# A change to a kernel

A Trainium2 kernel in Tile for eight cores. Each change is traced through the code before it is run; then its result is given, and at the end why.

## The inputs

From the reference program:

~~~python
kernel_name = 'mk_xattn_ffn_d1_seqx_r2_272f84'
~~~

The reference program's inputs, by name, type and shape, before any split over the cores:

~~~text
x: bfloat16 [2, 1024, 2048]
ctx_4096: bfloat16 [2, 2048, 2048]
L0_xattn_x1_scale: bfloat16 [1]
L0_xattn_x1_zp: bfloat16 [1]
L0_xattn_x2_scale: bfloat16 [1]
L0_xattn_x2_zp: bfloat16 [1]
L0_ffn_W_base: bfloat16 [2048, 2048]
L0_ffn_b_base: bfloat16 [2048]
L0_ffn_W_router: bfloat16 [8, 2048]
L0_ffn_lora_A: bfloat16 [8, 16, 2048]
L0_ffn_lora_B: bfloat16 [8, 2048, 16]
~~~

## The kernel

This version passes the check below.

~~~python
from contextlib import ExitStack
import concourse.bass as bass
import concourse.tile as tile
from concourse import mybir
from concourse.masks import make_identity
from concourse.libnrt import PhysicalAddress, get_dma_mask_from_physical, logical_to_physical_core_id
BF = mybir.dt.bfloat16
FP16 = mybir.dt.float16
F32 = mybir.dt.float32
U32 = mybir.dt.uint32
OP = mybir.AluOpType
AF = mybir.ActivationFunctionType
ET = mybir.EngineType
def input_shard_spec():
    return {
        "x": ("core_a", ("core_b", "hbm"), None),
        "ctx_4096": ("core_a", None, None),
        "L0_ffn_lora_A": (None, None, ("core_a", "core_b", "hbm")),
        "L0_ffn_W_router": (None, ("core_a", "core_b", "hbm")),
    }
def kernel(tc, ins, outs):
    nc = tc.nc
    x = ins["x"][:].flatten_outer_dims()
    ctx = ins["ctx_4096"][:].flatten_outer_dims()
    W = ins["L0_ffn_W_base"][:]
    bvec = ins["L0_ffn_b_base"][:]
    Wr = ins["L0_ffn_W_router"][:]
    lA = ins["L0_ffn_lora_A"][:].rearrange("e r d -> (e r) d")
    lB = ins["L0_ffn_lora_B"][:]
    out = outs[0][:].flatten_outer_dims()
    outv = out.rearrange("(r t p) d -> t p r d", r=8, t=2)
    NK = 16
    groups = [list(range(8))]
    def after(a, b):
        tc.add_manual_dep(
            a.ins,
            b.ins.name,
            mybir.DependencyInfo(mybir.DependencyClass.Sync, mybir.DependencyReason.DATA),
            reason="order",
        )
    with (
        tc.sbuf_pool(name="big", bufs=1) as big,
        tc.sbuf_pool(name="sm", bufs=1) as sm,
        tc.psum_pool(name="ps", bufs=8) as psp,
        tc.manual_schedule(engines={ET.PE, ET.DVE, ET.Activation, ET.Pool, ET.SP}),
    ):
        xs = [sm.tile([128, 2048], BF, name=f"xs{t}") for t in range(2)]
        brow = sm.tile([128, 512], BF, name="brow")
        onesb = sm.tile([128, 128], BF, name="onesb")
        nc.vector.memset(onesb[:], 1.0)
        qs = sm.tile([128, 4], BF, name="qs")
        qn = ("L0_xattn_x1_scale", "L0_xattn_x2_scale", "L0_xattn_x1_zp", "L0_xattn_x2_zp")
        for c in range(4):
            (nc.scalar if c % 2 else nc.sync).dma_start(
                out=xs[0][:, 512 * c : 512 * c + 512], in_=x[0:128, 512 * c : 512 * c + 512]
            )
        def load_q(i, eng):
            eng.dma_start(out=qs[:, i : i + 1], in_=ins[qn[i]][:].partition_broadcast(128))
        nc.gpsimd.dma_start(out=brow[0:128:32, :], in_=bvec.rearrange("(a b) -> a b", a=4))
        load_q(0, nc.gpsimd)
        load_q(1, nc.gpsimd)
        load_q(2, nc.scalar)
        ctxs = [big.tile([128, 2, 2048], BF, name=f"ctx{p}") for p in range(8)]
        ctx_loads = []
        def load_ctx(k):
            ctx_loads.append(nc.sync.dma_start(out=ctxs[k // 2][:, k % 2, :], in_=ctx[128 * k : 128 * k + 128, :]))
        load_ctx(0)
        load_q(3, nc.sync)
        nc.sync.dma_start(out=xs[1][:], in_=x[128:256, :])
        pid = nc.sync.partition_id()
        Wn = big.tile([128, 2, 2048], BF, name="Wn")
        def load_w(ob):
            n = 32 if ob else 64
            for i in range(128 // n):
                nc.sync.dma_start(
                    out=Wn[n * i : n * i + n, ob, :], in_=W[bass.ds(pid * n + 1024 * ob + 8 * n * i, n), :]
                )
        lBn = sm.tile([128, 2, 8, 16], BF, name="lBn")
        lAn = sm.tile([128, 256], BF, name="lAn")
        Wrn = sm.tile([8, 256], BF, name="Wrn")
        load_ctx(1)
        load_w(0)
        load_w(1)
        load_ctx(2)
        load_ctx(3)
        lb = [(0, 0), (0, 1), (1, 0), (1, 1), (1, 2), (1, 3)]
        for k in range(4, 10):
            load_ctx(k)
            ob, i = lb[k - 4]
            n = 32 if ob else 64
            nc.sync.dma_start(
                out=lBn[n * i : n * i + n, ob],
                in_=lB[:, bass.ds(pid * n + 1024 * ob + 8 * n * i, n), :].rearrange("e o r -> o e r"),
            )
        nc.sync.dma_start(out=lAn[:], in_=lA)
        nc.sync.dma_start(out=Wrn[:], in_=Wr)
        for k in range(10, NK):
            load_ctx(k)
        bias = sm.tile([128, 2048], BF, name="bias")
        identb = sm.tile([128, 128], BF, name="identb")
        ident16 = sm.tile([128, 128], FP16, name="ident16")
        iota8 = sm.tile([128, 8], F32, name="iota8")
        mhalf = sm.tile([128, 1], F32, name="mhalf")
        sh = sm.tile([128, 4], F32, name="sh")
        st1 = sm.tile([128, 21], F32, name="st1b")
        warm = sm.tile([128, 1], F32, name="warm")
        nc.gpsimd.memset(mhalf[:], -0.5)
        nc.scalar.activation(warm[:], mhalf[:], AF.Identity, bias=mhalf[:], scale=1.0)
        make_identity(nc, ident16[:])
        nc.gpsimd.tensor_copy(identb[:], ident16[:])
        nc.gpsimd.memset(st1[:, 18:19], 512.0)
        for e in range(8):
            nc.gpsimd.memset(iota8[:, e : e + 1], float(e))
        sc = sm.tile([128, 4], F32, name="sc")
        inv = sm.tile([128, 2], F32, name="inv")
        zo = sm.tile([128, 2], F32, name="zo")
        nzo = sm.tile([128, 2], F32, name="nzo")
        s12 = sm.tile([128, 1], F32, name="s12")
        nsz = sm.tile([128, 1], F32, name="nsz")
        ssq = sm.tile([128, 1], F32, name="ssq")
        def scalars():
            nc.vector.tensor_copy(sc[:, 0:2], qs[:, 0:2])
            nc.vector.tensor_scalar(zo[:, 0:1], qs[:, 2:3], 1024.0, None, OP.add)
            nc.vector.reciprocal(inv[:], sc[:, 0:2])
            nc.vector.tensor_scalar(zo[:, 1:2], qs[:, 3:4], 1024.0, None, OP.add)
            nc.vector.tensor_scalar(nzo[:], zo[:], -1.0, None, OP.mult)
            nc.vector.tensor_tensor(s12[:], sc[:, 0:1], sc[:, 1:2], OP.mult)
            nc.vector.tensor_tensor(nsz[:], s12[:], nzo[:, 1:2], OP.mult)
        xqT = [sm.tile([128, NK, 128], FP16, name=f"xqT{t}") for t in range(2)]
        x1 = [sm.tile([128, 2048], F32, name=f"x1_{t}") for t in range(2)]
        xq = [sm.tile([128, 2048], FP16, name=f"xq{t}") for t in range(2)]
        st = [sm.tile([128, 4, 6], F32, name=f"st{t}") for t in range(4)]
        mv = [sm.tile([128, 2], F32, name=f"mv{t}") for t in range(4)]
        ve = [sm.tile([128, 1], F32, name=f"ve{t}") for t in range(4)]
        rs = [sm.tile([128, 1], F32, name=f"rs{t}") for t in range(4)]
        nm = [sm.tile([128, 1], F32, name=f"nm{t}") for t in range(4)]
        B = [sm.tile([128, 1], F32, name=f"B{t}") for t in range(2)]
        def x_bn(t, c):
            dst = st1[:, 6 * c : 6 * c + 6] if t else st[0][:, c, :]
            nc.vector.bn_stats(dst, xs[t][:, 512 * c : 512 * c + 512])
        def x1_part_act():
            src = xs[1][:, 1536:2048]
            junk = x1[1][:, 0:512]
            nc.scalar.activation(sh[:, 0:1], src[:, 0:1], AF.Identity, scale=-1.0)
            nc.scalar.activation(junk, src, AF.Identity, bias=sh[:, 0:1], scale=1.0, accum_out=sh[:, 1:2])
            nc.scalar.activation(junk, src, AF.Square, bias=sh[:, 0:1], scale=1.0, accum_out=sh[:, 2:3])
        def x1_part_stats():
            nc.vector.scalar_tensor_tensor(sh[:, 3:4], sh[:, 1:2], 1.0 / 512, sh[:, 1:2], OP.mult, OP.mult)
            nc.vector.scalar_tensor_tensor(st1[:, 19:20], sh[:, 1:2], 1.0 / 512, sh[:, 0:1], OP.mult, OP.subtract)
            nc.vector.tensor_tensor(st1[:, 20:21], sh[:, 2:3], sh[:, 3:4], OP.subtract)
        def rstd(i):
            nc.vector.bn_aggr(mv[i][:], st1[:] if i == 1 else st[i][:])
            if i < 2:
                nc.vector.tensor_scalar(ve[i][:], mv[i][:, 1:2], 1e-5, ssq[:], OP.add, OP.mult)
            else:
                nc.vector.tensor_scalar(ve[i][:], mv[i][:, 1:2], 1e-5, None, OP.add)
            nc.gpsimd.tensor_tensor(rs[i][:], ve[i][:], mhalf[:], OP.pow)
        def x_b(t):
            nc.vector.scalar_tensor_tensor(B[t][:], mv[t][:, 0:1], rs[t][:], zo[:, 0:1], OP.mult, OP.subtract)
        def x_q(t, k0, n):
            sl = slice(128 * k0, 128 * (k0 + n))
            nc.vector.tensor_scalar(xq[t][:, sl], xs[t][:, sl], rs[t][:], B[t][:], OP.mult, OP.subtract)
            nc.vector.tensor_scalar(xq[t][:, sl], xq[t][:, sl], 1024.0, 1279.0, OP.max, OP.min)
        def tr(src, k0, n):
            pt = psp.tile([128, n, 128], FP16, name="ps", tag="ps")
            for k in range(n):
                nc.tensor.transpose(pt[:, k, :], src[:, 128 * (k0 + k) : 128 * (k0 + k) + 128], ident16[:])
            return pt
        def trh(dst, src, ident, ks):
            for k in ks:
                for h in range(2):
                    p = slice(64 * h, 64 * h + 64)
                    nc.tensor.transpose(dst[h][:, k, :], src[p, 128 * k : 128 * k + 128], ident[p, p])
        def halfbanks(dtype):
            return [psp.tile([128, NK, 64], dtype, name="ps", tag="ps") for _ in range(2)]
        def x_ev(t, k0, n, pt, eng="a"):
            pt = pt[:, :, :]
            if eng == "v":
                nc.vector.tensor_scalar(xqT[t][:, k0 : k0 + n, :], pt, nzo[:, 0:1], None, OP.add)
                return
            nc.scalar.activation(xqT[t][:, k0 : k0 + n, :], pt, AF.Identity, bias=nzo[:, 0:1], scale=1.0)
        def x_tr(t, k0, n, eng="a"):
            x_ev(t, k0, n, tr(xq[t], k0, n), eng)
        rsum = [sm.tile([128, 1], F32, name=f"rsum{t}") for t in range(2)]
        corr = [sm.tile([128, 1], F32, name=f"corr{t}") for t in range(2)]
        def xc_rowsum(t):
            nc.scalar.activation(
                x1[t][:].bitcast(FP16)[:, 0:2048], xq[t][:], AF.Identity, bias=nzo[:, 0:1], scale=1.0, accum_out=rsum[t][:]
            )
        def xc_add(t):
            nc.vector.tensor_tensor(corr[t][:], rsum[t][:], nsz[:], OP.mult)
            if t:
                nc.scalar.activation(x1[t][:], xs[t][:], AF.Identity, bias=corr[t][:], scale=1.0)
            else:
                nc.vector.tensor_scalar(x1[t][:], xs[t][:], corr[t][:], None, OP.add)
        WTm = big.tile([128, 4, 17, 64], BF, name="WTm")
        ATm = sm.tile([128, 2, 136], BF, name="ATm")
        WTa = [big.tile([128, 8, 17 * 64], BF, name=f"WTa{j}") for j in range(4)]
        ATa = sm.tile([128, 8, 2 * 136], BF, name="ATa")
        def w_tr(ob, gs=(0, 1)):
            pts = []
            for g in gs:
                pt = psp.tile([128, 8, 2, 64], BF, name="ps", tag="ps")
                for kk in range(8):
                    k = 8 * g + kk
                    nc.tensor.transpose(
                        pt[:, kk].rearrange("p j i -> p (j i)"), Wn[:, ob, 128 * k : 128 * k + 128], identb[:]
                    )
                pts.append(pt)
            return pts
        def w_ev(ob, g, pt):
            nc.scalar.copy(
                WTm[:, 2 * ob : 2 * ob + 2, 8 * g : 8 * g + 8, :].rearrange("p j k i -> p k j i"), pt[:]
            )
        def prep_lora():
            pt = psp.tile([128, 1024], BF, name="ps", tag="ps")
            for ob in range(2):
                nc.tensor.transpose(
                    pt[:, 128 * ob : 128 * ob + 128], lBn[:, ob].rearrange("p e r -> p (e r)"), identb[:]
                )
            for kk in range(2):
                nc.tensor.transpose(pt[:, 256 + 128 * kk : 384 + 128 * kk], lAn[:, 128 * kk : 128 * kk + 128], identb[:])
                nc.tensor.transpose(
                    pt[:, 512 + 8 * kk : 520 + 8 * kk], Wrn[:, 128 * kk : 128 * kk + 128], identb[0:8, 0:8]
                )
            nc.scalar.copy(WTm[:, :, 16, :], pt[:, 0:256].rearrange("p (j i) -> p j i", j=4))
            nc.scalar.copy(ATm[:, :, 0:128], pt[:, 256:512].rearrange("p (k e) -> p k e", k=2))
            nc.scalar.copy(ATm[:, :, 128:136], pt[:, 512:528].rearrange("p (k e) -> p k e", k=2))
        def cq(k):
            src = ctxs[k // 2][:, k % 2, :]
            return src, src.bitcast(FP16)
        def cq1(k, eng):
            src, q = cq(k)
            for e, sl in eng:
                if e == "a":
                    nc.scalar.activation(q[:, sl], src[:, sl], AF.Identity, bias=zo[:, 1:2], scale=inv[:, 1:2])
                elif e == "p":
                    nc.gpsimd.tensor_scalar(q[:, sl], src[:, sl], inv[:, 1:2], zo[:, 1:2], OP.mult, OP.add)
                else:
                    nc.vector.tensor_scalar(q[:, sl], src[:, sl], inv[:, 1:2], zo[:, 1:2], OP.mult, OP.add)
        lo, hi, al = slice(0, 1024), slice(1024, 2048), slice(0, 2048)
        def cq2(k, sl=al):
            _, q = cq(k)
            nc.vector.tensor_scalar(q[:, sl], q[:, sl], 1024.0, 1279.0, OP.max, OP.min)
        pat = [[], []]
        def mm(t, k, c):
            nc.tensor.matmul(
                pat[t][c][:],
                xqT[t][:, k, :],
                cq(k)[1][:, 512 * c : 512 * c + 512],
                start=(k == 0),
                stop=(k == NK - 1),
            )
        def attn(t, k):
            for c in range(4 - t):
                if k == 0:
                    pat[t].append(psp.tile([128, 512], F32, name="ps", tag="ps"))
                mm(t, k, c)
        pb = [psp.tile([128, 512], F32, name="ps", tag="ps") for _ in range(4)]
        for c in range(4):
            p = slice(32 * c, 32 * c + 1)
            nc.tensor.matmul(pb[c][:], onesb[p, :], brow[p, :], start=True, stop=True)
        for c in range(4):
            nc.scalar.copy(bias[:, 512 * c : 512 * c + 512], pb[c][:])
        pw = psp.tile([128, 512], F32, name="ps", tag="ps")
        def warm_pe(n):
            for i in range(n):
                nc.tensor.matmul(pw[:], xs[0][:, 1024:1152], xs[0][:, 1024:1536], start=True, stop=True)
        warm_pe(8)
        x_bn(0, 0)
        x_bn(0, 1)
        x_bn(0, 2)
        x_bn(0, 3)
        nc.vector.tensor_tensor(ssq[:], qs[:, 0:1], qs[:, 0:1], OP.mult)
        rstd(0)
        scalars()
        cq1(0, [("a", lo), ("p", hi)])
        x_b(0)
        x_q(0, 0, 4)
        p0 = tr(xq[0], 0, 1)
        p1 = tr(xq[0], 1, 3)
        cq2(0, lo)
        x_ev(0, 0, 1, p0, "v")
        x1_part_act()
        x_ev(0, 1, 3, p1)
        cq2(0, hi)
        attn(0, 0)
        x_bn(1, 0)
        x_bn(1, 1)
        x1_part_stats()
        x_bn(1, 2)
        cq1(1, [("a", lo), ("p", hi)])
        w0 = w_tr(0)
        w_ev(0, 0, w0[0])
        w_ev(0, 1, w0[1])
        rstd(1)
        cq2(1, lo)
        cq2(1, hi)
        attn(0, 1)
        x_b(1)
        x_q(1, 0, 4)
        w10 = w_tr(1, [0])
        p0 = tr(xq[1], 0, 1)
        x_ev(1, 0, 1, p0, "v")
        p1 = tr(xq[1], 1, 3)
        x_ev(1, 1, 3, p1, "v")
        w11 = w_tr(1, [1])
        cq1(2, [("v", lo), ("p", hi)])
        cq2(2, lo)
        cq2(2, hi)
        cq1(3, [("v", al)])
        cq2(3)
        x_q(0, 4, 4)
        w_ev(1, 0, w10[0])
        w_ev(1, 1, w11[0])
        attn(1, 0)
        attn(1, 1)
        def quant(g, second=(("a", al),), one=(("p", al),)):
            if one:
                cq1(g, one)
            cq1(g + 1, second)
            if g == 4:
                x_ev(1, 4, 4, p14)
            cq2(g)
            if g == 4:
                x_q(0, 8, 8)
            cq1(g + 2, [("v", al)])
            cq2(g + 1)
            cq2(g + 2)
        attn(0, 2)
        attn(1, 2)
        x_q(1, 4, 4)
        mm(0, 3, 0)
        mm(0, 3, 1)
        p04 = tr(xq[0], 4, 4)
        mm(0, 3, 2)
        mm(0, 3, 3)
        attn(1, 3)
        cq1(4, [("p", lo), ("a", hi)])
        x_ev(0, 4, 4, p04)
        p14 = tr(xq[1], 4, 4)
        quant(4, [("p", hi), ("a", lo)], ())
        stack = ExitStack()
        cc = stack.enter_context(
            tc.collective(replica_groups=groups, shared_outs=[ATa[:], *[w[:] for w in WTa]], sems=5)
        )
        attn(0, 4)
        attn(1, 4)
        x_tr(0, 8, 8)
        x_q(1, 8, 8)
        quant(7)
        attn(0, 5)
        attn(0, 6)
        x_tr(1, 8, 8)
        attn(1, 5)
        xc_rowsum(0)
        quant(10)
        xc_rowsum(1)
        xc_add(0)
        def bdiff(j, a, b):
            n = 64 if j < 2 else 32
            u, v = WTm[:, j, 8 * a : 8 * a + 8, 0:n], WTm[:, j, 8 * b : 8 * b + 8, 0:n]
            nc.gpsimd.tensor_tensor(u, u, v, OP.subtract)
        bdiff(1, 0, 1)
        k1 = 6
        for k in range(7, 13):
            while k1 < 0.75 * k + 0.1:
                attn(1, k1)
                k1 += 1
            attn(0, k)
            if k == 9:
                prep_lora()
                quant(13)
                xc_add(1)
        if True:
            for i, (dst, src) in enumerate(
                [(WTa[1][:], WTm[:, 1].rearrange("p k i -> p (k i)"))]
                + [(ATa[:], ATm[:].rearrange("p a b -> p (a b)"))]
                + [(WTa[j][:], WTm[:, j].rearrange("p k i -> p (k i)")) for j in (2, 3, 0)]
            ):
                if i >= 2:
                    bdiff(*((2, 1, 0), (3, 0, 1), (0, 1, 0))[i - 2])
                inc = cc.remote_dma_broadcast_einops(dst, src, remote_sem=cc.sems[i], repeat="R p f -> S p R f")
                if i == 0:
                    after(cc.last_trigger, ctx_loads[11])
                cc.wait_inc(cc.sems[i], inc, acquire=[dst])
            stack.close()
        xfT = [sm.tile([128, NK, 128], FP16, name=f"xfT{t}", tag=f"xqT{t}") for t in range(2)]
        xf = [sm.tile([128, 2048], FP16, name=f"xf{t}", tag=f"xs{t}") for t in range(2)]
        hwT = [sm.tile([128, 128], BF, name=f"hwT{t}") for t in range(2)]
        def ln2_ev(t, c):
            sl = slice(512 * c, 512 * c + 512)
            nc.vector.scalar_tensor_tensor(x1[t][:, sl], pat[t][c][:], s12[:], x1[t][:, sl], OP.mult, OP.add)
            nc.vector.bn_stats(st[2 + t][:, c, :], x1[t][:, sl])
        def ln2_xf(t):
            nc.vector.scalar_tensor_tensor(nm[2 + t][:], mv[2 + t][:, 0:1], -1.0, rs[2 + t][:], OP.mult, OP.mult)
            nc.vector.tensor_scalar(xf[t][:, 0:1024], x1[t][:, 0:1024], rs[2 + t][:], nm[2 + t][:], OP.mult, OP.add)
            nc.scalar.activation(
                xf[t][:, 1024:2048], x1[t][:, 1024:2048], AF.Identity, bias=nm[2 + t][:], scale=rs[2 + t][:]
            )
        def ln2_tr(t, both_act=False):
            pt = halfbanks(FP16)
            trh(pt, xf[t], ident16, range(NK))
            if both_act:
                nc.scalar.copy(xfT[t][:, :, 0:64], pt[0][:])
            else:
                nc.vector.tensor_copy(xfT[t][:, :, 0:64], pt[0][:])
            nc.scalar.copy(xfT[t][:, :, 64:128], pt[1][:])
        def addbias(t, j=None):
            sl = slice(0, 2048) if j is None else slice(512 * j, 512 * j + 512)
            nc.gpsimd.tensor_tensor(x1[t][:, sl], x1[t][:, sl], bias[:, sl], OP.add)
        ph = [None, None]
        def lora_h(t, ks):
            if 0 in ks:
                ph[t] = psp.tile([128, 136], F32, name="ps", tag="ps")
            for k in ks:
                nc.tensor.matmul(
                    ph[t][:],
                    xfT[t][:, k, :],
                    ATa[:, k // 2, 136 * (k % 2) : 136 * (k % 2) + 136],
                    start=(k == 0),
                    stop=(k == NK - 1),
                )
        def small(n, t, shape, dt=F32):
            return sm.tile(shape, dt, name=f"{n}_{t}")
        hw = [sm.tile([128, 8, 16], BF, name=f"hw{t}") for t in range(2)]
        def router(t, mid=None):
            lg = small("lg", t, [128, 8])
            nc.vector.tensor_copy(lg[:], ph[t][:, 128:136])
            mx = small("mx", t, [128, 8])
            nc.vector.max(mx[:], lg[:])
            ix = small("ix", t, [128, 8], U32)
            d = small("d", t, [128, 1])
            nc.vector.tensor_tensor(d[:], mx[:, 1:2], mx[:, 0:1], OP.subtract)
            e = small("e", t, [128, 1])
            nc.scalar.activation(e[:], d[:], AF.Exp)
            nc.vector.max_index(ix[:], mx[:], lg[:])
            ixf = small("ixf", t, [128, 2])
            nc.vector.tensor_copy(ixf[:], ix[:, 0:2])
            den = small("den", t, [128, 1])
            nc.vector.tensor_scalar(den[:], e[:], 1.0, 0.5, OP.add, OP.mult)
            p0 = small("p0", t, [128, 1])
            nc.vector.reciprocal(p0[:], den[:])
            p1 = small("p1", t, [128, 1])
            nc.vector.tensor_tensor(p1[:], p0[:], e[:], OP.mult)
            if mid:
                mid()
            w0 = small("w0", t, [128, 8])
            nc.vector.tensor_scalar(w0[:], iota8[:], ixf[:, 0:1], p0[:], OP.is_equal, OP.mult)
            w1 = small("w1", t, [128, 8])
            nc.vector.tensor_scalar(w1[:], iota8[:], ixf[:, 1:2], p1[:], OP.is_equal, OP.mult)
            w = small("ws", t, [128, 8])
            nc.vector.tensor_tensor(w[:], w0[:], w1[:], OP.add)
            nc.vector.tensor_tensor(
                hw[t][:],
                ph[t][:, 0:128].rearrange("p (e r) -> p e r", e=8),
                w[:].unsqueeze(2).to_broadcast([128, 8, 16]),
                OP.mult,
            )
        def hw_t(t, copy=nc.scalar.copy):
            pt = psp.tile([128, 128], BF, name="ps", tag="ps")
            nc.tensor.transpose(pt[:], hw[t][:].rearrange("p e r -> p (e r)"), identb[:])
            copy(hwT[t][:], pt[:])
        osb = [sm.tile([128, 2048], BF, name=f"osb{t}", tag=f"xq{t}") for t in range(2)]
        comb = [sm.tile([128, 8, 128], FP16, name="comb0")[:]]
        lo8, hi8 = slice(0, 8), slice(8, 16)
        def acomb(eng, i, a, b, op):
            eng.tensor_tensor(comb[i], xfT[a[0]][:, a[1], :], xfT[b[0]][:, b[1], :], op)
        def wcols(j, k0, n, u=None):
            v = WTa[j][:, :, 64 * k0 : 64 * (k0 + n)]
            if u is None:
                return v
            return v.rearrange("p r (k i) -> p r k i", i=64)[:, :, :, 32 * u : 32 * u + 32]
        def bcomb(eng, dst, a, u=None, k0=0, n=8):
            n = 1 if dst[1] == 2 else n
            o = wcols(dst[0], 8 * dst[1] + k0, n, u)
            eng.tensor_tensor(o, o, wcols(a[0], 8 * a[1] + k0, n, u), OP.add)
        def bank(u=None):
            return psp.tile([128, 512 if u is None else 256], F32, name="ps", tag="ps")
        def wk(j, k, u):
            c = 64 * k if u is None else 64 * k + 32 * u
            return WTa[j][:, :, c : c + (64 if u is None else 32)]
        def prod(ps, lhs, k0, j, h, u=None, ks=range(8), start=True, stop=False):
            for k in ks:
                nc.tensor.matmul(
                    ps[:], lhs[:, k0 + k, :], wk(j, 8 * h + k, u), start=start and k == 0, stop=stop and k == 7
                )
        def lora(ps, t, j, u=None):
            nc.tensor.matmul(ps[:], hwT[t][:], wk(j, 16, u), start=False, stop=True)
        def cols(j, u=None, h=None):
            c, w = (512 * j, 512) if u is None else (512 * j + 256 * u, 256)
            return slice(c, c + w) if h is None else slice(c + 256 * h, c + 256 * h + 256)
        def upd(t, j, src, op, u=None):
            v = x1[t][:, cols(j, u)]
            nc.vector.tensor_tensor(v, v, src[:], op)
        def padd(t, j, src, u=None):
            v = x1[t][:, cols(j, u)]
            nc.gpsimd.tensor_tensor(v, v, src, OP.add)
        def outp(ps, t, j, u=None, h=None):
            sl = cols(j, u, h)
            src = ps[:] if h is None else ps[:, 256 * h : 256 * h + 256]
            nc.vector.tensor_tensor(osb[t][:, sl], src, x1[t][:, sl], OP.add)
        order = [(0, 1280, 256), (0, 512, 512), (0, 1536, 512), (1, 1024, 256)]
        order += [(1, 0, 256), (1, 256, 256), (0, 0, 256), (0, 256, 256), (1, 512, 256), (1, 768, 256)]
        order += [(1, 1280, 256), (0, 1024, 256), (1, 1536, 256), (1, 1792, 256)]
        flat = [c[:].rearrange("p a b -> p (a b)") for c in ctxs]
        recv = []
        n512, room = 0, 4096 * sum(w == 512 for _, _, w in order)
        for t, o, w in order:
            at = room if w == 256 else 4096 * n512
            recv.append(flat[at // 4096][:, at % 4096 : at % 4096 + 8 * w].rearrange("p (r f) -> p r f", r=8))
            if w == 256:
                room += 2048
            else:
                n512 += 1
        def send(cc, i):
            t, o, w = order[i]
            mine = osb[t][:, o : o + w]
            total = 3 * 16 + 4 * 8
            for arm in tc.SwitchCoreId([ET.Pool, ET.SP], n=256):
                rank = arm.logical % 8
                if rank:
                    dst = logical_to_physical_core_id(arm.logical - rank, arm.node_id_4)
                    mask = get_dma_mask_from_physical(arm.pa.phys, dst)
                    pd = PhysicalAddress.from_phys(dst, node_id=arm.node_id_4)
                    cc.remote_dma(
                        recv[i][:, rank, :],
                        mine,
                        remote_sem=cc.sems[i],
                        pid=pd.pnc,
                        routing_id=pd.rid,
                        dma_engine_mask=mask,
                    )
                else:
                    if i == 0:
                        cc.wait_entry_barrier(synchronizes=[recv[0]])
                    own = {0: (1, 0), 1: ()}.get(i, (i,))
                    for t_, o_, w_ in [order[n] for n in own]:
                        nc.sync.dma_start(
                            out=outv[t_][:, 0, o_ : o_ + w_], in_=osb[t_][:, o_ : o_ + w_]
                        )
                    cc.wait_inc(cc.sems[i], total, acquire=[recv[i]])
                    nc.sync.dma_start(out=outv[t][:, 1:8, o : o + w], in_=recv[i][:, 1:8, :])
        def halves(ps, t, j, i):
            for h in range(2):
                outp(ps, t, j, h=h)
                send(cc, i + h)
        while k1 < 12:
            attn(1, k1)
            k1 += 1
        for c in range(4):
            for k in range(13, 16):
                mm(0, k, c)
            ln2_ev(0, c)
        rstd(2)
        ln2_xf(0)
        while k1 < 13:
            attn(1, k1)
            k1 += 1
        for c in range(3):
            for k in range(13, 16):
                mm(1, k, c)
        pat[1].append(psp.tile([128, 512], F32, name="ps", tag="ps"))
        for k in range(NK):
            mm(1, k, 3)
            if k == 11:
                ln2_tr(0)
        pool, dve = nc.gpsimd, nc.vector
        acomb(pool, 0, (0, lo8), (0, hi8), OP.add)
        lora_h(0, range(16))
        m3 = bank()
        prod(m3, xfT[0], 0, 1, 0, stop=True)
        for c in range(4):
            ln2_ev(1, c)
        for j in (1, 2, 3):
            addbias(0, j)
        rstd(3)
        router(0, lambda: ln2_xf(1))
        upd(0, 1, m3, OP.add)
        upd(1, 1, m3, OP.add)
        m5 = bank()
        prod(m5, comb[0], 0, 1, 1)
        g2 = bank(1)
        prod(g2, xfT[0], 0, 2, 0, 1)
        prod(g2, xfT[0], 8, 2, 1, 1, start=False)
        g3 = bank(1)
        prod(g3, xfT[0], 0, 3, 0, 1)
        ln2_tr(1, True)
        hw_t(0, nc.vector.tensor_copy)
        prod(g3, xfT[0], 8, 3, 1, 1, start=False)
        lora(m5, 0, 1)
        lora(g2, 0, 2, 1)
        lora(g3, 0, 3, 1)
        n3 = bank(0)
        prod(n3, xfT[0], 0, 3, 0, 0, stop=True)
        for t in range(2):
            cc2 = sm.tile([128, 2, 8, 128], FP16, name=f"comb12_{t}", tag=f"xs{t}")
            comb += [cc2[:, 0], cc2[:, 1]]
        outp(m5, 0, 1)
        outp(g2, 0, 2, 1)
        outp(g3, 0, 3, 1)
        upd(0, 0, m5, OP.subtract)
        acomb(dve, 1, (1, lo8), (1, hi8), OP.add)
        upd(0, 3, n3, OP.add, 0)
        lora_h(1, range(16))
        n5 = bank(0)
        prod(n5, comb[0], 0, 3, 1, 0)
        lora(n5, 0, 3, 0)
        addbias(1, 2)
        addbias(1, 1)
        acomb(pool, 4, (0, hi8), (1, hi8), OP.subtract)
        stack = ExitStack()
        cc = stack.enter_context(tc.collective(replica_groups=groups, shared_outs=recv, sems=len(order)))
        send(cc, 0)
        acomb(pool, 3, (1, lo8), (0, lo8), OP.subtract)
        send(cc, 1)
        snaps = big.tile([128, 2, 768], F32, name="snap", tag="Wn")
        snap, snap1 = snaps[:, 0, 0:512], snaps[:, 1, 0:512]
        nap, nap1 = snaps[:, 0, 512:768], snaps[:, 1, 512:768]
        n4 = bank(0)
        prod(n4, xfT[1], 8, 2, 1, 0, stop=True)
        def n5_out():
            outp(n5, 0, 3, 0)
        router(1, n5_out)
        nc.scalar.copy(nap, n4[:])
        addbias(1, 0)
        padd(1, 2, nap, 0)
        upd(1, 3, n3, OP.add, 0)
        upd(0, 2, n5, OP.subtract, 0)
        acomb(dve, 2, (0, lo8), (1, hi8), OP.add)
        send(cc, 2)
        padd(0, 2, nap, 0)
        addbias(0, 0)
        n2 = bank(0)
        prod(n2, comb[1], 0, 2, 0, 0)
        m4 = bank()
        prod(m4, xfT[1], 8, 0, 1, ks=range(4))
        hw_t(1)
        prod(m4, xfT[1], 8, 0, 1, ks=range(4, 8), stop=True)
        nc.scalar.copy(snap, m4[:])
        lora(n2, 1, 2, 0)
        bcomb(dve, (1, 1), (0, 0))
        m2 = bank()
        prod(m2, comb[1], 0, 0, 0)
        lora(m2, 1, 0)
        outp(n2, 1, 2, 0)
        padd(1, 0, snap)
        send(cc, 3)
        padd(0, 0, snap)
        bcomb(dve, (0, 1), (1, 1))
        halves(m2, 1, 0, 4)
        bcomb(dve, (1, 2), (0, 2))
        bcomb(dve, (1, 0), (1, 1), k0=0, n=4)
        bcomb(dve, (1, 0), (1, 1), k0=4, n=4)
        bcomb(dve, (3, 2), (2, 2), 0)
        m1 = bank()
        prod(m1, comb[2], 0, 1, 1, stop=True)
        nc.scalar.copy(snap1, m1[:])
        padd(0, 0, snap1)
        padd(1, 1, snap1)
        upd(1, 3, n2, OP.subtract, 0)
        for h in range(2):
            m7 = bank(0)
            for k in range(8):
                nc.tensor.matmul(
                    m7[:], comb[4][:, k, :], wk(0, 8 + k, None)[:, 4 * h : 4 * h + 4], start=k == 0, stop=False
                )
            nc.tensor.matmul(m7[:], hwT[0][:], wk(1, 16, None)[:, 4 * h : 4 * h + 4], start=False, stop=True)
            sl = slice(256 * h, 256 * h + 256)
            dve.tensor_tensor(osb[0][:, sl], m7[:], x1[0][:, sl], OP.add)
            send(cc, 6 + h)
        upd(1, 1, m2, OP.subtract)
        bcomb(dve, (3, 1), (2, 0), 0, 0, 4)
        addbias(1, 3)
        m6 = bank()
        prod(m6, comb[3], 0, 1, 0)
        lora(m6, 1, 1)
        halves(m6, 1, 1, 8)
        bcomb(dve, (3, 1), (2, 0), 0, 4, 4)
        f2 = bank(1)
        prod(f2, xfT[1], 0, 2, 0, 1)
        prod(f2, xfT[1], 8, 2, 1, 1, start=False)
        lora(f2, 1, 2, 1)
        bcomb(dve, (2, 1), (3, 1), 0)
        outp(f2, 1, 2, 1)
        send(cc, 10)
        bcomb(dve, (3, 0), (3, 1), 0)
        n1 = bank(0)
        prod(n1, comb[2], 0, 3, 1, 0, stop=True)
        nc.scalar.copy(nap1, n1[:])
        padd(0, 2, nap1, 0)
        padd(1, 3, nap1, 0)
        n7 = bank(0)
        prod(n7, comb[4], 0, 2, 1, 0)
        lora(n7, 0, 3, 0)
        outp(n7, 0, 2, 0)
        send(cc, 11)
        n6 = bank(0)
        prod(n6, comb[3], 0, 3, 0, 0)
        lora(n6, 1, 3, 0)
        outp(n6, 1, 3, 0)
        send(cc, 12)
        f3 = bank(1)
        prod(f3, xfT[1], 0, 3, 0, 1)
        prod(f3, xfT[1], 8, 3, 1, 1, start=False)
        lora(f3, 1, 3, 1)
        outp(f3, 1, 3, 1)
        send(cc, 13)
        stack.close()
~~~

## The check

Each version is built for the chip and then run in the instruction-level simulator with its race detector on. The run must end, and the outputs must be finite and agree with the reference within bounds. A version can fail by a data race, a semaphore race, a deadlock, NaN or inf, wrong values, a read of memory that it has not written, or a refusal by the build. The simulator fills memory that was never written with NaN and refuses most reads of bytes that still belong to an earlier tile. Tile gives a tile its slot at its first write; tiles of one tag take their slots in the order in which the code first writes them, while other ready work may be reordered; a deadlock over slots is found when the kernel is built.

## Change 1, to the kernel above

~~~diff
--- before.py
+++ after.py
@@ -171,16 +171,25 @@
                 for h in range(2):
                     p = slice(64 * h, 64 * h + 64)
                     nc.tensor.transpose(dst[h][:, k, :], src[p, 128 * k : 128 * k + 128], ident[p, p])
-        def halfbanks(dtype):
-            return [psp.tile([128, NK, 64], dtype, name="ps", tag="ps") for _ in range(2)]
+        def halfbanks(dtype, n=NK):
+            return [psp.tile([128, n, 64], dtype, name="ps", tag="ps") for _ in range(2)]
         def x_ev(t, k0, n, pt, eng="a"):
             pt = pt[:, :, :]
             if eng == "v":
                 nc.vector.tensor_scalar(xqT[t][:, k0 : k0 + n, :], pt, nzo[:, 0:1], None, OP.add)
                 return
             nc.scalar.activation(xqT[t][:, k0 : k0 + n, :], pt, AF.Identity, bias=nzo[:, 0:1], scale=1.0)
-        def x_tr(t, k0, n, eng="a"):
-            x_ev(t, k0, n, tr(xq[t], k0, n), eng)
+        def x_trh(t, k0, n):
+            pt = halfbanks(FP16, n)
+            trh(pt, xq[t][:, 128 * k0 :], ident16, range(n))
+            return pt
+        def x_evh(t, k0, n, pt, eng="aa"):
+            for h in range(2):
+                dst = xqT[t][:, k0 : k0 + n, 64 * h : 64 * h + 64]
+                if eng[h] == "v":
+                    nc.vector.tensor_scalar(dst, pt[h][:], nzo[:, 0:1], None, OP.add)
+                else:
+                    nc.scalar.activation(dst, pt[h][:], AF.Identity, bias=nzo[:, 0:1], scale=1.0)
         rsum = [sm.tile([128, 1], F32, name=f"rsum{t}") for t in range(2)]
         corr = [sm.tile([128, 1], F32, name=f"corr{t}") for t in range(2)]
         def xc_rowsum(t):
@@ -252,10 +261,15 @@
                 stop=(k == NK - 1),
             )
         def attn(t, k):
-            for c in range(4 - t):
+            for c in range(4 - 2 * t):
                 if k == 0:
                     pat[t].append(psp.tile([128, 512], F32, name="ps", tag="ps"))
                 mm(t, k, c)
+            if len(pat[1]) > 2 and t:
+                for kk in range(catch[0], k + 1):
+                    mm(1, kk, 2)
+                catch[0] = k + 1
+        catch = [0]
         pb = [psp.tile([128, 512], F32, name="ps", tag="ps") for _ in range(4)]
         for c in range(4):
             p = slice(32 * c, 32 * c + 1)
@@ -320,7 +334,7 @@
                 cq1(g, one)
             cq1(g + 1, second)
             if g == 4:
-                x_ev(1, 4, 4, p14)
+                x_evh(1, 4, 4, p14)
             cq2(g)
             if g == 4:
                 x_q(0, 8, 8)
@@ -332,13 +346,13 @@
         x_q(1, 4, 4)
         mm(0, 3, 0)
         mm(0, 3, 1)
-        p04 = tr(xq[0], 4, 4)
+        p04 = x_trh(0, 4, 4)
         mm(0, 3, 2)
         mm(0, 3, 3)
         attn(1, 3)
         cq1(4, [("p", lo), ("a", hi)])
-        x_ev(0, 4, 4, p04)
-        p14 = tr(xq[1], 4, 4)
+        x_evh(0, 4, 4, p04)
+        p14 = x_trh(1, 4, 4)
         quant(4, [("p", hi), ("a", lo)], ())
         stack = ExitStack()
         cc = stack.enter_context(
@@ -346,12 +360,13 @@
         )
         attn(0, 4)
         attn(1, 4)
-        x_tr(0, 8, 8)
+        x_evh(0, 8, 8, x_trh(0, 8, 8))
         x_q(1, 8, 8)
         quant(7)
         attn(0, 5)
         attn(0, 6)
-        x_tr(1, 8, 8)
+        x_evh(1, 8, 8, x_trh(1, 8, 8))
+        pat[1].append(psp.tile([128, 512], F32, name="ps", tag="ps"))
         attn(1, 5)
         xc_rowsum(0)
         quant(10)
~~~

### Trace

1. Hunks in order.
 - `halfbanks(dtype, n=NK)`: PSUM tag "ps", tile shape [128, n, 64].
 - `x_tr` is removed. `x_trh(t, k0, n)` and `x_evh(t, k0, n, pt, eng="aa")` are added: they read `xq[t]`, write two "ps" tiles, then write column halves of `xqT[t]`.
 - `attn`: `range(4 - 2 * t)`, so t=1 keeps two accumulators, plus a catch-up loop on `pat[1][2]` with state `catch`.
 - `quant(4)`: evacuates `p14` by `x_evh`.
 - `p04`, `p14` come from `x_trh(.., 4, 4)`.
 - Both (t, 8, 8) transposes go through `x_trh`/`x_evh`. Then `pat[1].append(...)` comes before `attn(1, 5)`.
 No semaphore and no SBUF tile is added.

2. `halfbanks`. Does the older caller change? `ln2_tr` calls `halfbanks(FP16)`, n=16: 16*64*2 = 2048 bytes, one bank as before. n=4 gives 512 bytes and n=8 gives 1024, each padded to a bank.

3. Indices in `x_trh`. `trh(pt, xq[t][:, 128 * k0 :], ident16, range(n))` reads `src[p, 128 * k : 128 * k + 128]`. For k0=4, k=0 this is columns 512:640; k=3 gives 896:1024. For k0=8, k=7 gives 1920:2048, the end of the 2048-wide row. The output for h is `dst[h][:, k, :]`, [128, 64], from 64 partitions by 128 columns. `ident[p, p]` for h=1 is rows and columns 64:128, a 64x64 identity that starts on the same partition as the data. `x_evh` puts half h into `xqT[t][:, k0:k0+n, 64h:64h+64]`, so token 64h+i lands in column 64h+i: the same layout as `tr` gave. Input, identity and output are all FP16, so the transpose output dtype matches its input, and integers 1024..1279 are exact in it.

4. PSUM rules for that transpose. The Trainium skill's PSUM page says 2-byte transposes write pairs as whole words, and land right when runs are even and start on 4 bytes. Here runs are 64 elements at 128-byte offsets: right. It also says a transpose clears the bank's bits; does any accumulator share the bank? Each tile has its own bank, so none does. The same page warns of two row tiles in one bank × quadrant: `dst[0]` takes only partitions 0:64 as input and `dst[1]` only 64:128, and they are separate tiles. A later pair reusing a bank is written only after the former tile was evacuated and released, which follows completion of its transposes. Closed by `dst[h]`.

5. `x_evh` operands. ACT reads a [128, n, 64] FP16 PSUM tile and writes an SBUF slice of the same shape, `bias=nzo[:, 0:1]`. `scalars()` wrote `nzo` long before. The "v" arm is unused with "aa". All four halves ranges (t=0,1; k 4..7 and 8..15) are covered for h=0 and h=1; k 0..3 still come from `x_ev`. `x_tr` has no remaining caller.

6. Slots up to `attn(1, 0)`. `pb` 4, `pw`, `p0`, `p1` make 8. `pat[0]` takes 4 slots, free by then or freed by the bias copies or `pw`. `w_tr(0)` takes 2, `w10`, `p0`, `p1`, `w11` follow: live at most pat[0] 4 + w10 + p0 + p1 + w11 = 8 once w0 is evacuated, and its `w_ev` calls stand earlier on ACT. `attn(1, 0)` now opens 2 tiles after `x_ev(1, 0, ..)` and `x_ev(1, 1, ..)` on DVE: 4 + w10 + w11 + 2 = 8. No wait on later work.

7. Can `x_trh(0, 4, 4)` starve, needing two slots? Held: 4 + 2 = 6. The other two were w10, w11, released by `w_ev(1, 0, ..)` and `w_ev(1, 1, ..)`, ahead on ACT of everything that depends on p04. Both tiles fit: 8.
 `x_trh(1, 4, 4)` on PE waits for `x_evh(0, 4, 4, p04)`. ACT reaches it after `cq1(4, ..)` hi, which needs only a loaded ctx and scalars. PE's `mm(0,3,*)` and `attn(1, 3)` precede the wait and need ctx 3 from earlier DVE work. No cycle.

8. Next trips. `x_evh(1, 4, 4, p14)` stands on ACT after `cq1(5)` lo. PE then runs `attn(0, 4)`, `attn(1, 4)`, whose ctx needs `cq2(4)` on DVE, and that needs Pool and ACT work already issued. `x_trh(0, 8, 8)` needs `x_q(0, 8, 8)` inside `quant(4)` and the p14 slots: both earlier. `x_evh(0, 8, 8, ..)` is ahead of `quant(7)` on ACT. `attn(0, 5)`, `attn(0, 6)` read ctx 5 and 6, finished in `quant(4)`. `x_trh(1, 8, 8)` needs `x_q(1, 8, 8)`, issued before `quant(7)`, and the previous pair's slots. Closed.

9. The late accumulator. `pat[1].append(...)` makes length 3; its first write is `mm(1, 0, 2)` inside `attn(1, 5)`, after the two columns c=0,1. Slots: 6 held plus the pair from step 8; it waits for one `x_evh(1, 8, 8)` evacuation, earlier on ACT and dependent only on earlier transposes. No other "ps" tile is first written between. Held becomes 7, one slot rotating, enough for `prep_lora`'s single tile, evacuated by its own copies.

10. Does column 2 see every k exactly once? For k=0..4, `len(pat[1])` is 2, so the catch-up is skipped. `attn(1, 5)`: kk = 0..5, `catch[0]` = 6. `attn(1, 6)`: kk = 6. The loop at k=12 runs while k1 < 9.1, so k1 ends at 10; the two `while` loops reach attn(1, 12): kk = 12. Then `for c in range(3)` with k 13..15 adds the last three. That is 0..15 once, `start` at k=0 and `stop` at 15. `catch = [0]` is bound before the first call. Columns 0 and 1 are likewise complete.

11. Are the old operands intact for kk=0..5? Was ctx 0 overwritten? `recv` views reuse `ctxs` only in the second collective, and no other write touches ctx k after its `cq2`. `xqT[1]` is replaced by `xfT` at `ln2_tr(1)`, a later tracked first write. `xc_rowsum` writes `x1`, not `xqT`. Intact.

12. The fourth tile. `pat[1].append` before `mm(1, k, 3)` gives index 3, as the list already has three entries. `ln2_ev(0, c)` has released pat[0] banks, so this tile and `ln2_tr(0)`'s two fit: 3 + 1 + 2 = 6 plus room.

13. Weighing. No fault was found. The riskiest new access is `mm(1, 0, 2)` in `attn(1, 5)`, a deferred accumulation into a bank just used by a transpose half; it is closed by `x_evh(1, 8, 8, x_trh(1, 8, 8))` standing ahead of it and by `for kk in range(catch[0], k + 1)` covering each k once. The forecast is that the version passes.

Verdict before the run: it passes the check (chance of passing: 93 in 100).

### Result

The version passed the check.

## Why change 1 passed

A near version deadlocked:

~~~text
concourse.bass_interp.DeadlockException: Deadlock detected!
Tile ps_431 (needed by I-433, InstMatmult from kernel.py::173) is waiting for a slot of tag 'ps' (without tag= or offset=, a tile's tag is its name) of pool 'ps' (bufs=8); all of that tag's slots are held by ps_289, ps_291, ps_293, ps_295, ps_373, ps_375, ps_377, ps_430.
If the tiles on a line above must be live at the same time, raise bufs= for their tag or give some of them another tag.
Core 0, ins I-434, InstMatmult from kernel.py::173 deadlocked waiting for instruction I-433, InstMatmult from kernel.py::173 to start in instruction I-434
[cut]
~~~

From that version to this one:

~~~diff
--- before.py
+++ after.py
@@ -262,8 +262,13 @@
             )
         def attn(t, k):
-            for c in range(4 - t):
+            for c in range(4 - 2 * t):
                 if k == 0:
                     pat[t].append(psp.tile([128, 512], F32, name="ps", tag="ps"))
                 mm(t, k, c)
+            if len(pat[1]) > 2 and t:
+                for kk in range(catch[0], k + 1):
+                    mm(1, kk, 2)
+                catch[0] = k + 1
+        catch = [0]
         pb = [psp.tile([128, 512], F32, name="ps", tag="ps") for _ in range(4)]
         for c in range(4):
@@ -330,5 +335,5 @@
             cq1(g + 1, second)
             if g == 4:
-                x_ev(1, 4, 4, p14)
+                x_evh(1, 4, 4, p14)
             cq2(g)
             if g == 4:
@@ -342,11 +347,11 @@
         mm(0, 3, 0)
         mm(0, 3, 1)
-        p04 = tr(xq[0], 4, 4)
+        p04 = x_trh(0, 4, 4)
         mm(0, 3, 2)
         mm(0, 3, 3)
         attn(1, 3)
         cq1(4, [("p", lo), ("a", hi)])
-        x_ev(0, 4, 4, p04)
-        p14 = tr(xq[1], 4, 4)
+        x_evh(0, 4, 4, p04)
+        p14 = x_trh(1, 4, 4)
         quant(4, [("p", hi), ("a", lo)], ())
         stack = ExitStack()
@@ -362,4 +367,5 @@
         attn(0, 6)
         x_evh(1, 8, 8, x_trh(1, 8, 8))
+        pat[1].append(psp.tile([128, 512], F32, name="ps", tag="ps"))
         attn(1, 5)
         xc_rowsum(0)
~~~

The tightest place is a half-split transpose while accumulators hold banks. `trh` writes `dst[0]` and then `dst[1]` for each k, and `x_evh` can release `dst[0]` only after its last transpose, which stands on PE behind the first write of `dst[1]`. So `x_trh` needs two free "ps" slots out of `bufs=8`.

In the passing version `for c in range(4 - 2 * t)` opens only two accumulators for t=1. `pat[0]` has four, so six are held and the pair takes the last two. The third, `pat[1].append(...)`, is created after `x_evh(1, 8, 8, x_trh(1, 8, 8))`, and its first write, `mm(1, 0, 2)`, comes later on PE. The ACT copies that free the pair do not need it. The catch-up loop then supplies kk = 0..5, so no term is lost.

The near version kept `range(4 - t)`: 4 + 3 = 7 accumulators. The message lists eight holders and one waiter, ps_431. By the header of the first hunk, line 173 is the `nc.tensor.transpose` in `trh`, and `x_trh(0, 8, 8)` is the first half-split pair there. So seven holders are those accumulators, ps_430 is `dst[0]` and ps_431 is `dst[1]`; the message gives the line and the tile numbers, and the matching to names comes from the code. The deciding rule, that a tile waits at its first write while all slots of its tag are held, is in the check's text and the message; the counts come from the code.

The trace in hindsight. The forecast was right. Steps 7 to 9 decided it: six held plus the pair makes eight, and the third accumulator is first written after the last pair. Step 6 has one false count: "`pb` 4, `pw`, `p0`, `p1` make 8"; 4 + 1 + 1 + 1 is 7. Its conclusion stands, since `pb` is released by the bias copies before more is needed. The rest recounts correctly, including k1 ending at 10 and column 2 covering k 0..15 once. The pass settles the doubts over slots when the kernel is built, and the one over the late `start` in the simulator. The PSUM rules of step 4 rest on the skill page; no chip run is shown.

To carry over. When a transpose is split into two PSUM tiles written alternately, count the accumulators held at each such call and check that two slots of the tag are free. If an accumulator is opened late to make room, check that its catch-up covers every k once.
